# A change to a kernel

A Trainium2 kernel in Tile for eight cores. Each change is traced through the code before it is run; then its result is given, and at the end why.

## The inputs

From the reference program:

~~~python
kernel_name = 'mk_sandwich_d1_jaxref_r8_1c7572'
~~~

The reference program's inputs, by name, type and shape, before any split over the cores:

~~~text
L0_attn_hidden_states: bfloat16 [2, 1024, 128]
L0_attn_W_basis: bfloat16 [64, 128]
L0_attn_W_v: bfloat16 [128, 128]
L0_attn_b_v: bfloat16 [128]
L0_attn_W_o: bfloat16 [128, 128]
L0_attn_b_o: bfloat16 [128]
L0_ffn_gate_w: bfloat16 [64, 128]
L0_ffn_gate_bias: bfloat16 [64]
L0_ffn_Wg: bfloat16 [64, 88, 128]
L0_ffn_Wu: bfloat16 [64, 88, 128]
L0_ffn_Wd: bfloat16 [64, 128, 88]
L0_ffn_Sg: bfloat16 [176, 128]
L0_ffn_Su: bfloat16 [176, 128]
L0_ffn_Sd: bfloat16 [128, 176]
~~~

## The kernel

This version passes the check below.

~~~python
import concourse.bass as bass
from concourse import mybir
from concourse.kernels.custom_comms.operand import get_peer_info
from concourse.libnrt import ArmIdentity
BF = mybir.dt.bfloat16
F32 = mybir.dt.float32
ACT = mybir.ActivationFunctionType
ALU = mybir.AluOpType
AX = mybir.AxisListType
NEG = -1.0e30
EPS = 1e-5
ARMS = 512
EVAC = {1, 3, 5, 8, 10, 11, 13, 14, 16, 17, 19}
POOL_SU = {1, 3, 5}
POOL_R = {1, 3, 5, 7, 9, 11, 13, 15, 17, 19}
def input_shard_spec():
    return {"L0_attn_hidden_states": ("core_a", None, None)}
def kernel(tc, ins, outs):
    with tc.manual_schedule():
        _body(tc, tc.nc, ins, outs[0])
def _body(tc, nc, ins, out):
    x_d = ins["L0_attn_hidden_states"][0].rearrange("(f p n) c -> p f n c", f=2, p=128)
    wg_d = ins["L0_ffn_Wg"][:, :, :].rearrange("e i h -> (e i) h")
    wu_d = ins["L0_ffn_Wu"][:, :, :].rearrange("e i h -> (e i) h")
    wd_d = ins["L0_ffn_Wd"][:, :, :]
    with (
        tc.sbuf_pool(name="const", bufs=1) as cp,
        tc.sbuf_pool(name="work", bufs=1) as wp,
        tc.sbuf_pool(name="ffn", bufs=8) as fp,
        tc.psum_pool(name="ps", bufs=1) as ps,
    ):
        def bank(k, dt=F32, name="b"):
            return ps.tile([128, 512 if dt == F32 else 1024], dt, tag=f"b{k}", name=f"{name}_{k}")
        def wt(shape, dt, name):
            return wp.tile(shape, dt, name=name)
        def ct(shape, dt, name):
            return cp.tile(shape, dt, name=name)
        x_sb = ct([128, 2, 4, 128], BF, "x_sb")
        wb = ct([64, 128], BF, "wb")
        wo = ct([128, 128], BF, "wo")
        wv = ct([128, 128], BF, "wv")
        bv = ct([128, 1], BF, "bv")
        bo = ct([1, 128], BF, "bo")
        gw = ct([64, 128], BF, "gw")
        gb = ct([1, 64], BF, "gb")
        sd = ct([128, 176], BF, "sd")
        wgT = ct([128, 5632], BF, "wgT")
        wuT = ct([128, 5632], BF, "wuT")
        wd = ct([128, 128, 44], BF, "wd")
        sgT = ct([128, 176], BF, "sgT")
        suT = ct([128, 176], BF, "suT")
        zt = ct([128, 256], BF, "zt")
        nc.gpsimd.memset(zt[:], 0.0)
        nc.sync.dma_start(out=x_sb[:, 0], in_=x_d[:, 0])
        nc.scalar.dma_start(out=x_sb[:, 1], in_=x_d[:, 1])
        nc.sync.dma_start(out=wb[:], in_=ins["L0_attn_W_basis"][:, :])
        nc.sync.dma_start(out=wo[:], in_=ins["L0_attn_W_o"][:, :])
        nc.gpsimd.dma_start(out=wv[:], in_=ins["L0_attn_W_v"][:, :])
        nc.gpsimd.dma_start(out=bv[:], in_=ins["L0_attn_b_v"][:].rearrange("(p o) -> p o", o=1))
        nc.gpsimd.dma_start(out=bo[:], in_=ins["L0_attn_b_o"][:].rearrange("(o p) -> o p", o=1))
        nc.sync.dma_start_transpose(out=wgT[:], in_=wg_d)
        nc.sync.dma_start_transpose(out=wuT[:], in_=wu_d)
        nc.sync.dma_start(out=wd[0:128:2], in_=wd_d[:, :, 0:44])
        nc.sync.dma_start(out=wd[1:128:2], in_=wd_d[:, :, 44:88])
        nc.sync.dma_start(out=sd[:], in_=ins["L0_ffn_Sd"][:, :])
        nc.sync.dma_start_transpose(out=sgT[:], in_=ins["L0_ffn_Sg"][:, :])
        nc.sync.dma_start_transpose(out=suT[:], in_=ins["L0_ffn_Su"][:, :])
        j_ve = nc.vector.snap(nc.vector.partition_id() % 4)
        every = [ct([128, 8, 128], BF, f"every{b}") for b in range(2)]
        for b in range(2):
            nc.vector.memset(every[b][:], 0.0)
        epst = ct([128, 1], F32, "epst")
        nc.vector.memset(epst[:], EPS)
        ones = ct([128, 128], BF, "ones")
        nc.vector.memset(ones[:], 1.0)
        halft = ct([128, 1], F32, "halft")
        nc.vector.memset(halft[:], 0.5)
        mhalf = ct([128, 1], F32, "mhalf")
        nc.vector.memset(mhalf[:], -0.5)
        ones1 = ct([1, 128], BF, "ones1")
        nc.vector.memset(ones1[:], 1.0)
        vaug = ct([128, 8, 129], BF, "vaug")
        nc.vector.memset(vaug[:, :, 128:129], 1.0)
        scr = ct([128, 1], F32, "scr")
        nc.scalar.activation(scr[:], epst[:], ACT.Sqrt)
        m_pe = nc.tensor.snap((3 - nc.tensor.partition_id() % 4) * 128)
        ident = ct([128, 128], BF, "ident")
        nc.gpsimd.affine_select(
            out=ident[:], in_=ones[:], pattern=[[-1, 128]], compare_op=ALU.is_equal, fill=0.0,
            base=0, channel_multiplier=1,
        )
        ident32 = ct([128, 128], F32, "ident32")
        wq = ct([128, 7, 128], BF, "wq")
        for a, b, base in ((0, 4, 0), (4, 7, -1)):
            nc.gpsimd.affine_select(
                out=wq[:, a:b, :], in_=zt[:, 0:128].unsqueeze(1).to_broadcast([128, b - a, 128]),
                pattern=[[0, b - a], [-1, 128]], compare_op=ALU.is_ge, fill=NEG, base=base, channel_multiplier=1,
            )
        wq_f = wq[:].rearrange("p n q -> p (n q)")
        mq = wq_f[:, bass.ds(m_pe, 512)]
        nc.gpsimd.dma_start(out=gw[:], in_=ins["L0_ffn_gate_w"][:, :])
        pws = [bank(3)]
        def spin(k, n=256):
            for _ in range(k):
                nc.tensor.matmul(pws[0][:, 0:n], lhsT=zt[:, 0:128], rhs=zt[:, 0:n], start=True, stop=True)
        spin(8)
        pA = bank(1)
        nc.tensor.matmul(pA[:, 0:128], lhsT=wb[:], rhs=wb[:], start=True, stop=True)
        pT = bank(2, BF)
        nc.tensor.transpose(pT[:, 0:128], wo[:], ident[:])
        A_sb = ct([128, 128], BF, "A_sb")
        woT = ct([128, 128], BF, "woT")
        spin(5)
        xn = ct([128, 8, 128], BF, "xn")
        xnT = ct([128, 8, 128], BF, "xnT")
        xqT = ct([128, 256], BF, "xqT")
        xnT_flat = xnT[:].rearrange("p b q -> p (b q)")
        st = [wt([128, 4, 6], F32, f"st{f}") for f in range(2)]
        mv = [wt([128, 4, 2], F32, f"mv{f}") for f in range(2)]
        sdv = [wt([128, 4], F32, f"sdv{f}") for f in range(2)]
        rs = [wt([128, 4], F32, f"rs{f}") for f in range(2)]
        nmr = [wt([128, 4], F32, f"nmr{f}") for f in range(2)]
        def stats(f, n):
            nc.vector.bn_stats(st[f][:, n, :], x_sb[:, f, n, :])
        def aggr(f, n):
            nc.vector.bn_aggr(mv[f][:, n, :], st[f][:, n, :])
        def root(f):
            nc.scalar.activation(sdv[f][:], mv[f][:, :, 1], ACT.Sqrt, bias=epst[:])
        def recip(f):
            nc.vector.reciprocal(rs[f][:], sdv[f][:])
        def negmean(f):
            nc.vector.scalar_tensor_tensor(nmr[f][:], mv[f][:, :, 0], -1.0, rs[f][:], ALU.mult, ALU.mult)
        def norm(f, n, eng):
            o, i = xn[:, f * 4 + n, :], x_sb[:, f, n, :]
            if eng is nc.scalar:
                nc.scalar.activation(o, i, ACT.Identity, scale=rs[f][:, n : n + 1], bias=nmr[f][:, n : n + 1])
            else:
                eng.tensor_scalar(o, i, mv[f][:, n, 0:1], rs[f][:, n : n + 1], ALU.subtract, ALU.mult)
        def turn(f, px, tiles):
            for n in tiles:
                nc.tensor.transpose(px[:, n * 128 : (n + 1) * 128], xn[:, f * 4 + n, :], ident[:])
        cols = {}
        def col(name, b, n=1):
            if (name, b) not in cols:
                cols[name, b] = wt([128, n], F32, f"{name}{b}")
            return cols[name, b]
        xqs = [x_sb[:, b, bass.ds(j_ve, 1), :].rearrange("p o c -> p (o c)") for b in range(2)]
        def ln_x(b):
            nc.vector.tensor_scalar(col("x64", b, 128)[:], xqs[b], 1.0 / 64, None, ALU.mult)
        def ln_y(b):
            nc.vector.tensor_scalar(
                col("vx", b)[:], mv[b][:, bass.ds(j_ve, 1), 1:2].rearrange("p o c -> p (o c)"), EPS, None, ALU.add
            )
        dst0 = xnT[:, 0:4, :].rearrange("p b c -> p (b c)")
        dst1 = xnT[:, 4:8, :].rearrange("p b c -> p (b c)")
        qT = wt([128, 256], BF, "qT")
        M_sb = ct([128, 128], BF, "M_sb")
        bbc = ct([128, 128], F32, "bbc")
        for n in range(4):
            stats(0, n)
        for n in range(4):
            aggr(0, n)
        root(0)
        stats(1, 0)
        stats(1, 1)
        recip(0)
        norm(0, 3, nc.gpsimd)
        stats(1, 2)
        negmean(0)
        stats(1, 3)
        norm(0, 0, nc.scalar)
        nc.scalar.copy(woT[:], pT[:, 0:128])
        for n in range(4):
            aggr(1, n)
        root(1)
        norm(0, 1, nc.vector)
        norm(0, 2, nc.vector)
        nc.gpsimd.dma_start(out=gb[:], in_=ins["L0_ffn_gate_bias"][:].rearrange("(o p) -> o p", o=1))
        nc.scalar.copy(A_sb[:], pA[:, 0:128])
        px0 = bank(5, BF)
        turn(0, px0, (0, 3, 1, 2))
        pM = bank(4)
        nc.tensor.matmul(pM[:, 0:128], lhsT=wv[:], rhs=woT[:], start=True, stop=True)
        pB = bank(2)
        nc.tensor.matmul(pB[:, 0:128], lhsT=bv[:].to_broadcast([128, 128]), rhs=woT[:], start=True, stop=False)
        nc.tensor.matmul(pB[:, 0:128], lhsT=ones1[:], rhs=bo[:], start=False, stop=True)
        recip(1)
        norm(1, 3, nc.gpsimd)
        nc.gpsimd.tensor_copy(ident32[:], ident[:])
        for n in range(3):
            norm(1, n, nc.vector)
        nc.scalar.copy(dst0[:], px0[:, 0:512])
        nc.scalar.copy(M_sb[:], pM[:, 0:128])
        nc.scalar.copy(bbc[:], pB[:, 0:128])
        nc.vector.tensor_copy(xqT[:, 0:128], px0[:, bass.ds(j_ve * 128, 128)])
        pSA = bank(6)
        nc.tensor.matmul(pSA[:], lhsT=ident[:], rhs=mq, start=True, stop=False, skip_group_check=True)
        pSB1 = bank(3)
        nc.tensor.matmul(pSB1[:], lhsT=ident[:], rhs=mq, start=True, stop=False, skip_group_check=True)
        px1 = bank(1, BF)
        turn(1, px1, range(4))
        pQA = bank(4)
        nc.tensor.matmul(pQA[:, 0:128], lhsT=A_sb[:], rhs=xqT[:, 0:128], start=True, stop=True)
        nc.scalar.copy(qT[:, 0:128], pQA[:, 0:128])
        ln_x(0)
        nc.vector.tensor_copy(xqT[:, 128:256], px1[:, bass.ds(j_ve * 128, 128)])
        ln_y(0)
        ln_y(1)
        nc.scalar.copy(dst1[:], px1[:, 0:512])
        nc.scalar.activation(scr[:], epst[:], ACT.Exp)
        def keymask(pS):
            for n in range(4):
                nc.tensor.matmul(
                    pS[:, n * 128 : (n + 1) * 128], lhsT=wq_f[:, bass.ds(m_pe + n * 128, 128)], rhs=ident[:],
                    start=(n == 0), stop=False, skip_group_check=True,
                )
        def scores_t(pS, grp):
            f = 0 if grp < 2 else 1
            qh = 0 if grp == 0 else 1
            for n in range(4):
                nc.tensor.matmul(
                    pS[:, n * 128 : (n + 1) * 128], lhsT=xnT[:, f * 4 + n, :], rhs=qT[:, qh * 128 : (qh + 1) * 128],
                    start=(grp == 1 and n == 0), stop=False, skip_group_check=True,
                )
        def probs(grp, pS):
            qh = 0 if grp == 0 else 1
            nc.tensor.matmul(
                pS[:].rearrange("p (n q) -> p n q", n=4),
                lhsT=negm[:, qh : qh + 1].to_broadcast([128, 128]),
                rhs=ident[:].unsqueeze(1).to_broadcast([128, 4, 128]),
                start=False, stop=True, skip_group_check=True,
            )
        def expo(grp, pS):
            pe = wt([128, 4, 128], BF, f"pe{grp}")
            nc.scalar.activation(pe[:].rearrange("p n q -> p (n q)"), pS[:], ACT.Exp, scale=0.125)
            return pe
        def vproj(f, pV):
            for n in range(4):
                nc.tensor.matmul(
                    pV[:, n * 128 : (n + 1) * 128], lhsT=xnT[:, f * 4 + n, :], rhs=M_sb[:],
                    start=(n == 0), stop=(n == 3), skip_group_check=True,
                )
        def attend(pO, srcs, k, total):
            for pe, base in srcs:
                for n in range(4):
                    nc.tensor.matmul(
                        pO[:, 0:129], lhsT=pe[:, n, :], rhs=vaug[:, base + n, :],
                        start=(k == 0), stop=(k == total - 1),
                    )
                    k += 1
        negm = wt([128, 2], BF, "negm")
        gwc = ct([64, 128], F32, "gwc")
        gsum = wt([64, 2], F32, "gsum")
        mB = wt([128, 2], F32, "mB")
        pS0 = bank(0)
        pQB = bank(7)
        nc.tensor.matmul(pQB[:, 0:128], lhsT=A_sb[:], rhs=xqT[:, 128:256], start=True, stop=True)
        nc.tensor.matmul(pSA[:], lhsT=qT[:, 0:128], rhs=xnT_flat[:, 0:512], start=False, stop=True, skip_group_check=True)
        nc.vector.tensor_copy(qT[:, 128:256], pQB[:, 0:128])
        pSB0 = bank(5)
        nc.tensor.matmul(pSB0[:], lhsT=qT[:, 128:256], rhs=xnT_flat[:, 0:512], start=True, stop=True)
        keymask(pS0)
        nc.tensor.matmul(pSB1[:], lhsT=qT[:, 128:256], rhs=xnT_flat[:, 512:1024], start=False, stop=True, skip_group_check=True)
        pS2 = bank(4)
        keymask(pS2)
        nc.vector.tensor_reduce(negm[:, 0:1], pSA[:], AX.X, ALU.max, negate=True)
        nc.vector.tensor_reduce(mB[:, 0:1], pSB0[:], AX.X, ALU.max)
        nc.vector.tensor_reduce(mB[:, 1:2], pSB1[:], AX.X, ALU.max)
        nc.vector.tensor_reduce(negm[:, 1:2], mB[:], AX.X, ALU.max, negate=True)
        scores_t(pS0, 0)
        probs(0, pS0)
        pe0 = expo(0, pS0)
        pV = [bank(2), bank(6)]
        pS1 = bank(1)
        for f in range(2):
            vproj(f, pV[f])
            nc.vector.tensor_tensor(
                vaug[:, f * 4 : f * 4 + 4, 0:128], pV[f][:].rearrange("p (n c) -> p n c", n=4),
                bbc[:].unsqueeze(1).to_broadcast([128, 4, 128]), ALU.add,
            )
            if f == 0:
                scores_t(pS1, 1)
        nc.scalar.activation(gwc[:], gw[:], ACT.Copy, accum_out=gsum[:, 0:1])
        probs(1, pS1)
        pe1 = expo(1, pS1)
        scores_t(pS2, 2)
        probs(2, pS2)
        pe2 = expo(2, pS2)
        nc.scalar.mul(gsum[:, 1:2], gsum[:, 0:1], -1.0 / 256)
        nc.scalar.activation(gwc[:], gw[:], ACT.Identity, scale=0.5, bias=gsum[:, 1:2])
        nc.scalar.activation(scr[:], epst[:], ACT.Silu)
        pO = [bank(7, name="pO"), bank(3, name="pO")]
        attend(pO[0], [(pe0, 0)], 0, 4)
        ln_x(1)
        attend(pO[1], [(pe1, 0)], 0, 8)
        attend(pO[1], [(pe2, 4)], 4, 8)
        SE = float(EPS ** 0.5)
        hT = ct([128, 256], BF, "hT")
        hTl = ct([128, 256], BF, "hTl")
        x1 = [wt([128, 128], F32, f"x1{b}") for b in range(2)]
        hh = [wt([128, 128], BF, f"hh{b}") for b in range(2)]
        hl = [wt([128, 128], BF, f"hl{b}") for b in range(2)]
        h32 = [wt([128, 128], F32, f"h32{b}") for b in range(2)]
        w = [wt([128, 128], F32, f"w{b}") for b in range(2)]
        def ln_a(b):
            V = nc.vector
            V.bn_stats(col("st1", b, 6)[:], pO[b][:, 0:128])
            V.tensor_scalar(col("es", b)[:], pO[b][:, 128:129], SE, None, ALU.mult)
        def ln_b(b):
            V = nc.vector
            V.bn_aggr(col("mv1", b, 2)[:], col("st1", b, 6)[:])
        def ln_c(b):
            V = nc.vector
            V.scalar_tensor_tensor(
                col("ve1", b)[:], col("es", b)[:], col("es", b)[:], col("mv1", b, 2)[:, 1:2], ALU.mult, ALU.add
            )
            nc.gpsimd.tensor_tensor(col("sd1", b)[:], col("ve1", b)[:], halft[:], ALU.pow)
        def ln_u(b):
            V = nc.vector
            U, mu = pO[b][:, 0:128], col("mv1", b, 2)[:, 0:1]
            V.scalar_tensor_tensor(
                col("ux", b, 128)[:], U, mu, col("x64", b, 128)[:], ALU.subtract, ALU.mult, accum_out=col("cx", b)[:]
            )
        def ln_k(b):
            var = col("mv1", b, 2)[:, 1:2]
            nc.vector.scalar_tensor_tensor(
                col("k0", b)[:], col("ve1", b)[:], col("vx", b)[:], var, ALU.mult, ALU.add
            )
        def ln_v(b):
            nc.vector.scalar_tensor_tensor(
                col("ve2", b)[:], col("cx", b)[:], col("sd1", b)[:], col("k0", b)[:], ALU.mult, ALU.add
            )
            nc.gpsimd.tensor_tensor(col("r2", b)[:], col("ve2", b)[:], mhalf[:], ALU.pow)
        def ln_w(b):
            nc.vector.scalar_tensor_tensor(w[b][:], xqs[b], col("sd1", b)[:], pO[b][:, 0:128], ALU.mult, ALU.add)
        def ln_m(b):
            mx = mv[b][:, bass.ds(j_ve, 1), 0:1].rearrange("p o c -> p (o c)")
            nc.vector.scalar_tensor_tensor(
                col("m2", b)[:], mx, col("sd1", b)[:], col("mv1", b, 2)[:, 0:1], ALU.mult, ALU.add
            )
        def ln_r1(b):
            nc.vector.reciprocal(col("r1", b)[:], col("sd1", b)[:])
        def ln_h(b):
            nc.vector.tensor_scalar(hh[b][:], w[b][:], col("m2", b)[:], col("r2", b)[:], ALU.subtract, ALU.mult)
        def resid(b):
            nc.gpsimd.tensor_scalar(
                x1[b][:], w[b][:], col("mv1", b, 2)[:, 0:1], col("r1", b)[:], ALU.subtract, ALU.mult
            )
        def wide(n, name):
            return wt([128, 2, n], F32, name)
        th2, sc2 = wide(64, "th2"), wide(64, "sc2")
        rw = wt([128, 2, 64, 2], BF, "rw")
        def grp(t):
            return t[:].rearrange("p (g e) -> p g e", g=8)
        def route(b):
            V = nc.vector
            sf, sf2, mk, mr, wsel = (col(n, b, 64) for n in ("sf", "sf2", "mk", "mr", "wsel"))
            m1, m2, gs, t8, gm, v8 = (col(n, b, 8) for n in ("m1", "mm", "gs", "t8", "gm", "v8"))
            ws = col("ws", b)
            yield V.scalar_tensor_tensor(sf[:], th2[:, b, :], 0.5, gbias[:], ALU.mult, ALU.add)
            yield V.tensor_reduce(m1[:], grp(sf), AX.X, ALU.max)
            yield V.match_replace(sf2[:], m1[:], sf[:], NEG)
            yield V.tensor_reduce(m2[:], grp(sf2), AX.X, ALU.max)
            yield V.tensor_tensor(gs[:], m1[:], m2[:], ALU.add)
            yield V.max(t8[:], gs[:])
            yield V.tensor_tensor(gm[:], gs[:], t8[:, 3:4].to_broadcast([128, 8]), ALU.is_ge)
            yield V.tensor_tensor(grp(mk), grp(sf), gm[:].unsqueeze(2).to_broadcast([128, 8, 8]), ALU.mult)
            yield V.max(v8[:], mk[:])
            yield V.match_replace(mr[:], v8[:], mk[:], NEG)
            yield V.scalar_tensor_tensor(wsel[:], mr[:], 0.5 * NEG, sc2[:, b, :], ALU.is_le, ALU.mult, accum_out=ws[:])
            yield V.tensor_scalar(ws[:], ws[:], 1e-20, None, ALU.add)
            yield V.reciprocal(ws[:], ws[:])
            yield V.tensor_scalar(
                rw[:, b], wsel[:].unsqueeze(2).to_broadcast([128, 64, 2]), ws[:], 2.5, ALU.mult, ALU.mult
            )
        gbias = ct([128, 64], F32, "gbias")
        gwT = ct([128, 64], F32, "gwT")
        pG = bank(0)
        nc.tensor.matmul(pG[:, 0:64], lhsT=ones1[:], rhs=gb[:], start=True, stop=True)
        pT2 = bank(5)
        nc.tensor.transpose(pT2[:, 0:64], gwc[:], ident32[0:64, 0:64])
        nc.scalar.activation(gbias[:], pG[:, 0:64], ACT.Identity, bias=halft[:])
        nc.scalar.copy(gwT[:], pT2[:, 0:64])
        wT = ct([128, 2, 128], F32, "wT")
        pW = [bank(1), bank(4)]
        pL = [bank(0), bank(5)]
        pH = [bank(2, BF, "pH"), None]
        def turn_w(b):
            nc.tensor.transpose(pW[b][:, 0:128], w[b][:], ident32[:])
            nc.scalar.copy(wT[:, b, :], pW[b][:, 0:128])
        def logits(b):
            nc.tensor.matmul(pL[b][:, 0:64], lhsT=wT[:, b, :], rhs=gwT[:], start=True, stop=True)
        def tanh(b):
            nc.scalar.activation(th2[:, b, :], pL[b][:, 0:64], ACT.Tanh, scale=col("r2", b)[:])
        def turn_h(b):
            nc.tensor.transpose(pH[b][:, 0:128], hh[b][:], ident[:])
        def put_h(b):
            nc.vector.tensor_copy(hT[:, b * 128 : (b + 1) * 128], pH[b][:, 0:128])
        pws[0] = bank(6)
        spin(8)
        ln_a(0)
        ln_b(0)
        ln_c(0)
        ln_u(0)
        ln_a(1)
        ln_k(0)
        ln_b(1)
        ln_c(1)
        ln_v(0)
        ln_u(1)
        ln_k(1)
        ln_w(0)
        turn_w(0)
        ln_v(1)
        ln_w(1)
        spin(2)
        turn_w(1)
        logits(0)
        ln_m(0)
        ln_m(1)
        ln_h(0)
        turn_h(0)
        tanh(0)
        ln_h(1)
        ln_r1(0)
        ln_r1(1)
        put_h(0)
        pH[1] = bank(7, BF, "pH")
        turn_h(1)
        put_h(1)
        logits(1)
        tanh(1)
        for b in range(2):
            nc.gpsimd.tensor_scalar(sc2[:, b, :], th2[:, b, :], 0.5, 0.5, ALU.mult, ALU.add)
        ring = [0]
        def nxt():
            k = ring[0] % 6
            ring[0] += 1
            return k
        def gate_up(u):
            pg = bank(nxt(), name="pg")
            pu = bank(nxt(), name="pu")
            for pp, wT, sT in ((pg, wgT, sgT), (pu, wuT, suT)):
                for ci in range(2):
                    lhsT = wT[:, 2 * u + ci : 5632 : 44] if u < 22 else sT[:, ci * 48 : ci * 48 + 128]
                    nc.tensor.matmul(pp[:, ci * 256 : (ci + 1) * 256], lhsT=lhsT, rhs=hT[:], start=True, stop=True)
            s = fp.tile([128, 512], BF, name="s")
            h0 = wt([128, 512], BF, f"h0_{u}")
            nc.scalar.activation(s[:], pg[:], ACT.Silu)
            if u in EVAC:
                ub = fp.tile([128, 512], BF, name="ub")
                nc.scalar.copy(ub[:], pu[:])
                todo[u] = [(nc.gpsimd if u in POOL_SU else nc.vector, h0[:], s[:], ub[:])]
            else:
                todo[u] = [(nc.vector, h0[:], s[:], pu[:])]
            return h0
        todo = {}
        def mult(u):
            for eng, o, a, b in todo.pop(u):
                eng.tensor_tensor(o, a, b, ALU.mult)
        hids = {}
        def weigh(u):
            if u == 22:
                hids[u] = h0s[u]
                return
            hids[u] = wt([128, 512], BF, f"hid_{u}")
            eng = nc.gpsimd if u in POOL_R else nc.vector
            eng.tensor_tensor(
                hids[u][:].rearrange("p (a t) -> p a t", a=2), h0s[u][:].rearrange("p (a t) -> p a t", a=2), R2f, ALU.mult
            )
        h0s = {}
        def unit(u):
            h0s[u] = gate_up(u)
            mult(u)
        ring[0] = 3
        rts = [route(0), route(1)]
        def steps(seq):
            for b in seq:
                next(rts[b], None)
        resid(0)
        resid(1)
        h0s[0] = gate_up(0)
        steps((0, 0, 1, 0, 1, 0, 1, 0))
        mult(0)
        unit(1)
        steps((1, 0) * 4)
        unit(2)
        unit(3)
        steps((1, 0) * 4)
        unit(4)
        steps((1, 0, 1, 1, 1))
        unit(5)
        unit(6)
        h0s[7] = gate_up(7)
        PRE = 8
        pR = bank(7)
        for b in range(2):
            nc.tensor.matmul(
                pR[:, b * 128 : (b + 1) * 128], lhsT=rw[:, b].rearrange("p e f -> p (e f)"), rhs=ident[:],
                start=True, stop=True,
            )
        R2 = ct([128, 256], BF, "R2")
        nc.scalar.copy(R2[:], pR[:, 0:256])
        R2f = R2[:].unsqueeze(1).to_broadcast([128, 2, 256])
        weigh(1)
        weigh(0)
        mult(7)
        weigh(2)
        order = list(range(PRE, 23))
        full = list(range(21)) + [22, 21]
        po = []
        sdT = ct([128, 2, 128], BF, "sdT")
        def down(u, blks=(0, 1)):
            for blk in blks:
                for ci in range(2):
                    nc.tensor.matmul(
                        po[blk][:, 0:128],
                        lhsT=hids[u][:, ci * 256 + blk * 128 : ci * 256 + (blk + 1) * 128],
                        rhs=wd[:, :, 2 * u + ci] if u < 22 else sdT[:, ci, :],
                        start=(u == full[0] and ci == 0), stop=(u == full[-1] and ci == 1),
                    )
        nd = 0
        nw = 3
        for i, u in enumerate(order):
            if u == 15:
                pT3 = bank(nxt(), BF)
                nc.tensor.transpose(pT3[:, 0:128], sd[:, 0:128], ident[:])
                nc.tensor.transpose(pT3[:, 128:256], sd[:, 48:176], ident[:])
                nc.scalar.copy(sdT[:].rearrange("p a c -> p (a c)"), pT3[:, 0:256])
                nc.gpsimd.memset(sdT[0:64, 1, :], 0.0)
                nc.gpsimd.memset(sdT[64:80, 1, :], 0.0)
            h0s[u] = gate_up(u)
            if u == 22:
                mult(u)
            for _ in range(2):
                if nw < min(PRE + i, 22):
                    weigh(nw)
                    nw += 1
            if u < 22:
                mult(u)
            if i >= 1:
                if not po:
                    po.extend([bank(6, name="po"), bank(7, name="po")])
                for _ in range(1):
                    if nd < nw - 1 and nd < 18:
                        down(full[nd])
                        nd += 1
        while nw < 22:
            weigh(nw)
            nw += 1
        weigh(22)
        for u in full[nd:21]:
            down(u)
        for blk in range(2):
            for u in full[21:]:
                down(u, (blk,))
        ov = out[:, :, :].rearrange("b (f p n) c -> p f b (n c)", f=2, p=128)
        nc.scalar.activation(scr[:], epst[:], ACT.Sqrt)
        pbs = [po[b][:, 0:128] for b in range(2)]
        y = [col("y", b, 128) for b in range(2)]
        mine = [ct([128, 128], BF, f"mine{b}") for b in range(2)]
        def fin_s(b):
            nc.vector.bn_stats(col("stf", b, 6)[:], pbs[b])
        def fin_a(b):
            nc.vector.bn_aggr(col("mvf", b, 2)[:], col("stf", b, 6)[:])
            nc.scalar.activation(col("sdf", b)[:], col("mvf", b, 2)[:, 1:2], ACT.Sqrt, bias=epst[:])
        def fin_y(b):
            nc.vector.tensor_scalar(y[b][:], pbs[b], col("mvf", b, 2)[:, 0:1], None, ALU.subtract)
        def fin_r(b):
            nc.vector.reciprocal(col("rf", b)[:], col("sdf", b)[:])
        def fin_o(b):
            nc.vector.scalar_tensor_tensor(mine[b][:], y[b][:], col("rf", b)[:], x1[b][:], ALU.mult, ALU.add)
        fin_s(0)
        fin_a(0)
        fin_s(1)
        fin_y(0)
        fin_r(0)
        fin_a(1)
        fin_o(0)
        fin_y(1)
        fin_r(1)
        fin_o(1)
        place = {}
        for k in range(ARMS):
            a = ArmIdentity(k, n=ARMS)
            place[a.node_id_4, a.logical] = a.pa
        with tc.collective(replica_groups=[list(range(8))], shared_outs=[every[0][:], every[1][:]], sems=2) as cc:
            for arm in tc.SwitchCoreId([mybir.EngineType.Pool], n=ARMS):
                rank = arm.logical % 8
                first = arm.logical - rank
                to = place[arm.node_id_4, first]
                hop = get_peer_info(arm.pa, to)
                for b in range(2):
                    cc.remote_dma(
                        every[b][:, rank, :], mine[b][:], remote_sem=cc.sems[b], pid=hop.peer_pid,
                        routing_id=hop.peer_routing_id, dma_engine_mask=hop.peer_dma_mask,
                    )
                if rank == 0:
                    total = sum(
                        get_peer_info(place[arm.node_id_4, first + r], to).peer_dma_mask.bit_count() for r in range(8)
                    )
                    for b in range(2):
                        cc.wait_inc(cc.sems[b], total, acquire=[every[b][:]])
        for b in range(2):
            eng = nc.sync if b == 0 else nc.scalar
            eng.dma_start(out=ov[:, b], in_=every[b][:].rearrange("p (b n) c -> p b (n c)", b=2))
~~~

## The check

Each version is built for the chip and then run in the instruction-level simulator with its race detector on. The run must end, and the outputs must be finite and agree with the reference within bounds. A version can fail by a data race, a semaphore race, a deadlock, NaN or inf, wrong values, a read of memory that it has not written, or a refusal by the build. The simulator fills memory that was never written with NaN and refuses most reads of bytes that still belong to an earlier tile. Tile gives a tile its slot at its first write; tiles of one tag take their slots in the order in which the code first writes them, while other ready work may be reordered; a deadlock over slots is found when the kernel is built.

## Change 1, to the kernel above

~~~diff
--- before.py
+++ after.py
@@ -1,3 +1,4 @@
+from contextlib import ExitStack
 import concourse.bass as bass
 from concourse import mybir
 from concourse.kernels.custom_comms.operand import get_peer_info
@@ -10,9 +11,9 @@
 NEG = -1.0e30
 EPS = 1e-5
 ARMS = 512
-EVAC = {1, 3, 5, 8, 10, 11, 13, 14, 16, 17, 19}
-POOL_SU = {1, 3, 5}
-POOL_R = {1, 3, 5, 7, 9, 11, 13, 15, 17, 19}
+EVAC = {0, 2, 5, 7, 9}
+POOL_SU = {0, 2}
+POOL_R = {1, 3, 5, 7, 9}
 def input_shard_spec():
     return {"L0_attn_hidden_states": ("core_a", None, None)}
 def kernel(tc, ins, outs):
@@ -26,9 +27,10 @@
     with (
         tc.sbuf_pool(name="const", bufs=1) as cp,
         tc.sbuf_pool(name="work", bufs=1) as wp,
-        tc.sbuf_pool(name="ffn", bufs=8) as fp,
-        tc.psum_pool(name="ps", bufs=1) as ps,
+        ExitStack() as outer,
     ):
+        front = ExitStack()
+        ps = front.enter_context(tc.psum_pool(name="ps", bufs=1))
         def bank(k, dt=F32, name="b"):
             return ps.tile([128, 512 if dt == F32 else 1024], dt, tag=f"b{k}", name=f"{name}_{k}")
         def wt(shape, dt, name):
@@ -67,8 +69,6 @@
         nc.sync.dma_start_transpose(out=suT[:], in_=ins["L0_ffn_Su"][:, :])
         j_ve = nc.vector.snap(nc.vector.partition_id() % 4)
         every = [ct([128, 8, 128], BF, f"every{b}") for b in range(2)]
-        for b in range(2):
-            nc.vector.memset(every[b][:], 0.0)
         epst = ct([128, 1], F32, "epst")
         nc.vector.memset(epst[:], EPS)
         ones = ct([128, 128], BF, "ones")
@@ -187,6 +187,8 @@
         recip(1)
         norm(1, 3, nc.gpsimd)
         nc.gpsimd.tensor_copy(ident32[:], ident[:])
+        for b in range(2):
+            nc.gpsimd.memset(every[b][:], 0.0)
         for n in range(3):
             norm(1, n, nc.vector)
         nc.scalar.copy(dst0[:], px0[:, 0:512])
@@ -432,68 +434,105 @@
         tanh(1)
         for b in range(2):
             nc.gpsimd.tensor_scalar(sc2[:, b, :], th2[:, b, :], 0.5, 0.5, ALU.mult, ALU.add)
+        front.close()
+        ps2 = outer.enter_context(tc.psum_pool(name="ps2", bufs=1))
         ring = [0]
-        def nxt():
-            k = ring[0] % 6
+        def double():
+            k = ring[0] % 3
             ring[0] += 1
-            return k
-        def gate_up(u):
-            pg = bank(nxt(), name="pg")
-            pu = bank(nxt(), name="pu")
-            for pp, wT, sT in ((pg, wgT, sgT), (pu, wuT, suT)):
+            return ps2.tile([128, 1024], F32, tag=f"d{k}", name=f"d_{k}")
+        def single(k, dt=F32):
+            return ps2.tile([128, 512 if dt == F32 else 1024], dt, tag=f"s{k}", name=f"s_{k}")
+        def fill(pp, wT, sT, u, at):
+            for ci in range(2):
+                lhsT = wT[:, 2 * u + ci : 5632 : 44] if u < 22 else sT[:, ci * 48 : ci * 48 + 128]
+                o = at * 512 + ci * 256
+                nc.tensor.matmul(pp[:, o : o + 256], lhsT=lhsT, rhs=hT[:], start=True, stop=True)
+        def members(p):
+            return (2 * p, 2 * p + 1) if p < 11 else (22,)
+        def ft(p, name):
+            return wt([128, 512 * len(members(p))], BF, f"{name}_{p}")
+        gt, ut, st_, h0s, ubs, hids = {}, {}, {}, {}, {}, {}
+        def gate(p, halves=False):
+            gt[p] = double()
+            st_[p] = ft(p, "s")
+            n = 512 * len(members(p))
+            for a, u in enumerate(members(p)):
+                fill(gt[p], wgT, sgT, u, a)
+                if halves:
+                    nc.scalar.activation(
+                        st_[p][:, a * 512 : (a + 1) * 512], gt[p][:, a * 512 : (a + 1) * 512], ACT.Silu
+                    )
+            if not halves:
+                nc.scalar.activation(st_[p][:], gt[p][:, 0:n], ACT.Silu)
+        def up(p):
+            ut[p] = double()
+            for a, u in enumerate(members(p)):
+                fill(ut[p], wuT, suT, u, a)
+            if p in EVAC:
+                ubs[p] = ft(p, "ub")
+                nc.scalar.copy(ubs[p][:], ut[p][:, 0 : 512 * len(members(p))])
+        def mult(p):
+            n = 512 * len(members(p))
+            h0s[p] = ft(p, "h0")
+            eng = nc.gpsimd if p in POOL_SU else nc.vector
+            eng.tensor_tensor(h0s[p][:], st_[p][:], ubs[p][:] if p in EVAC else ut[p][:, 0:n], ALU.mult)
+            if p == 11:
+                hids[p] = h0s[p]
+        def weigh(p):
+            hids[p] = ft(p, "hid")
+            if p in POOL_R:
+                for a in range(2):
+                    sl = slice(a * 512, (a + 1) * 512)
+                    nc.gpsimd.tensor_tensor(
+                        hids[p][:, sl].rearrange("p (a t) -> p a t", a=2),
+                        h0s[p][:, sl].rearrange("p (a t) -> p a t", a=2), R2f[:, 0:2], ALU.mult,
+                    )
+            else:
+                nc.vector.tensor_tensor(
+                    hids[p][:].rearrange("p (a t) -> p a t", a=4), h0s[p][:].rearrange("p (a t) -> p a t", a=4),
+                    R2f, ALU.mult,
+                )
+        full = list(range(22)) + [22]
+        po = []
+        sdT = ct([128, 2, 128], BF, "sdT")
+        def down(u, blks=(0, 1)):
+            p, a = (u // 2, u % 2) if u < 22 else (11, 0)
+            for blk in blks:
                 for ci in range(2):
-                    lhsT = wT[:, 2 * u + ci : 5632 : 44] if u < 22 else sT[:, ci * 48 : ci * 48 + 128]
-                    nc.tensor.matmul(pp[:, ci * 256 : (ci + 1) * 256], lhsT=lhsT, rhs=hT[:], start=True, stop=True)
-            s = fp.tile([128, 512], BF, name="s")
-            h0 = wt([128, 512], BF, f"h0_{u}")
-            nc.scalar.activation(s[:], pg[:], ACT.Silu)
-            if u in EVAC:
-                ub = fp.tile([128, 512], BF, name="ub")
-                nc.scalar.copy(ub[:], pu[:])
-                todo[u] = [(nc.gpsimd if u in POOL_SU else nc.vector, h0[:], s[:], ub[:])]
-            else:
-                todo[u] = [(nc.vector, h0[:], s[:], pu[:])]
-            return h0
-        todo = {}
-        def mult(u):
-            for eng, o, a, b in todo.pop(u):
-                eng.tensor_tensor(o, a, b, ALU.mult)
-        hids = {}
-        def weigh(u):
-            if u == 22:
-                hids[u] = h0s[u]
-                return
-            hids[u] = wt([128, 512], BF, f"hid_{u}")
-            eng = nc.gpsimd if u in POOL_R else nc.vector
-            eng.tensor_tensor(
-                hids[u][:].rearrange("p (a t) -> p a t", a=2), h0s[u][:].rearrange("p (a t) -> p a t", a=2), R2f, ALU.mult
-            )
-        h0s = {}
-        def unit(u):
-            h0s[u] = gate_up(u)
-            mult(u)
-        ring[0] = 3
+                    o = a * 512 + ci * 256 + blk * 128
+                    nc.tensor.matmul(
+                        po[blk][:, 0:128], lhsT=hids[p][:, o : o + 128],
+                        rhs=wd[:, :, 2 * u + ci] if u < 22 else sdT[:, ci, :],
+                        start=(u == full[0] and ci == 0), stop=(u == full[-1] and ci == 1),
+                    )
+        nd = [0]
+        def downs(k):
+            for u in full[nd[0] : nd[0] + k]:
+                down(u)
+            nd[0] += k
         rts = [route(0), route(1)]
         def steps(seq):
             for b in seq:
                 next(rts[b], None)
+        gate(0, halves=True)
+        up(0)
+        steps((0, 0, 1, 0, 1, 0, 1, 0, 1, 0, 1, 0))
+        mult(0)
+        gate(1)
+        up(1)
         resid(0)
+        steps((1, 0, 1, 0))
+        mult(1)
+        gate(2)
+        up(2)
+        steps((1, 0) * 6)
+        mult(2)
+        gate(3)
+        up(3)
+        mult(3)
         resid(1)
-        h0s[0] = gate_up(0)
-        steps((0, 0, 1, 0, 1, 0, 1, 0))
-        mult(0)
-        unit(1)
-        steps((1, 0) * 4)
-        unit(2)
-        unit(3)
-        steps((1, 0) * 4)
-        unit(4)
-        steps((1, 0, 1, 1, 1))
-        unit(5)
-        unit(6)
-        h0s[7] = gate_up(7)
-        PRE = 8
-        pR = bank(7)
+        pR = single(1)
         for b in range(2):
             nc.tensor.matmul(
                 pR[:, b * 128 : (b + 1) * 128], lhsT=rw[:, b].rearrange("p e f -> p (e f)"), rhs=ident[:],
@@ -501,58 +540,65 @@
             )
         R2 = ct([128, 256], BF, "R2")
         nc.scalar.copy(R2[:], pR[:, 0:256])
-        R2f = R2[:].unsqueeze(1).to_broadcast([128, 2, 256])
+        R2f = R2[:].unsqueeze(1).to_broadcast([128, 4, 256])
+        gate(4)
+        up(4)
         weigh(1)
         weigh(0)
+        mult(4)
+        gate(5)
+        up(5)
+        po.extend([single(0), single(1)])
+        weigh(2)
+        mult(5)
+        downs(2)
+        gate(6)
+        weigh(3)
+        downs(1)
+        up(6)
+        weigh(4)
+        mult(6)
+        downs(2)
+        gate(7)
+        weigh(5)
+        downs(1)
+        up(7)
         mult(7)
-        weigh(2)
-        order = list(range(PRE, 23))
-        full = list(range(21)) + [22, 21]
-        po = []
-        sdT = ct([128, 2, 128], BF, "sdT")
-        def down(u, blks=(0, 1)):
-            for blk in blks:
-                for ci in range(2):
-                    nc.tensor.matmul(
-                        po[blk][:, 0:128],
-                        lhsT=hids[u][:, ci * 256 + blk * 128 : ci * 256 + (blk + 1) * 128],
-                        rhs=wd[:, :, 2 * u + ci] if u < 22 else sdT[:, ci, :],
-                        start=(u == full[0] and ci == 0), stop=(u == full[-1] and ci == 1),
-                    )
-        nd = 0
-        nw = 3
-        for i, u in enumerate(order):
-            if u == 15:
-                pT3 = bank(nxt(), BF)
-                nc.tensor.transpose(pT3[:, 0:128], sd[:, 0:128], ident[:])
-                nc.tensor.transpose(pT3[:, 128:256], sd[:, 48:176], ident[:])
-                nc.scalar.copy(sdT[:].rearrange("p a c -> p (a c)"), pT3[:, 0:256])
-                nc.gpsimd.memset(sdT[0:64, 1, :], 0.0)
-                nc.gpsimd.memset(sdT[64:80, 1, :], 0.0)
-            h0s[u] = gate_up(u)
-            if u == 22:
-                mult(u)
-            for _ in range(2):
-                if nw < min(PRE + i, 22):
-                    weigh(nw)
-                    nw += 1
-            if u < 22:
-                mult(u)
-            if i >= 1:
-                if not po:
-                    po.extend([bank(6, name="po"), bank(7, name="po")])
-                for _ in range(1):
-                    if nd < nw - 1 and nd < 18:
-                        down(full[nd])
-                        nd += 1
-        while nw < 22:
-            weigh(nw)
-            nw += 1
-        weigh(22)
-        for u in full[nd:21]:
-            down(u)
+        downs(2)
+        gate(8)
+        weigh(6)
+        downs(1)
+        up(8)
+        mult(8)
+        downs(1)
+        gate(9)
+        weigh(7)
+        downs(1)
+        up(9)
+        mult(9)
+        downs(1)
+        gate(10)
+        weigh(8)
+        downs(1)
+        up(10)
+        mult(10)
+        pT3 = ps2.tile([128, 2048], BF, tag="d%d" % (ring[0] % 3), name="pT3")
+        ring[0] += 1
+        nc.tensor.transpose(pT3[:, 0:128], sd[:, 0:128], ident[:])
+        nc.tensor.transpose(pT3[:, 128:256], sd[:, 48:176], ident[:])
+        nc.scalar.copy(sdT[:].rearrange("p a c -> p (a c)"), pT3[:, 0:256])
+        nc.vector.memset(sdT[0:64, 1, :], 0.0)
+        nc.vector.memset(sdT[64:80, 1, :], 0.0)
+        gate(11)
+        weigh(9)
+        downs(1)
+        up(11)
+        mult(11)
+        weigh(10)
+        full = full[0 : nd[0]] + [u for u in full[nd[0] :] if u not in (20, 21)] + [20, 21]
+        downs(19 - nd[0])
         for blk in range(2):
-            for u in full[21:]:
+            for u in full[19:]:
                 down(u, (blk,))
         ov = out[:, :, :].rearrange("b (f p n) c -> p f b (n c)", f=2, p=128)
         nc.scalar.activation(scr[:], epst[:], ACT.Sqrt)
@@ -572,8 +618,8 @@
             nc.vector.scalar_tensor_tensor(mine[b][:], y[b][:], col("rf", b)[:], x1[b][:], ALU.mult, ALU.add)
         fin_s(0)
         fin_a(0)
+        fin_y(0)
         fin_s(1)
-        fin_y(0)
         fin_r(0)
         fin_a(1)
         fin_o(0)
~~~

### Trace

1. The hunks in order.
   - Imports: `ExitStack`.
   - Constants: `EVAC`, `POOL_SU` and `POOL_R` now count pairs of units.
   - Pools: `ffn` goes; `ps` is opened through `front`.
   - Head: the `every` memsets leave the vector queue, and reappear on gpsimd after the `ident32` copy.
   - FFN: `front.close()`, then pool `ps2` with tags d0..d2 ([128,1024] F32) and s0, s1; functions `gate`, `up`, `mult`, `weigh`, `downs` by pair; new `steps` sequences for `route`; `resid` calls moved.
   - Tail of FFN: `R2f` gets 4 groups, a hand-written pair schedule follows, `sdT` memsets move to vector, `full` is rebuilt.
   - End: `fin_y(0)` goes before `fin_s(1)`.

2. `every`. The memsets write all of [128,8,128] for both b on gpsimd, which has an SBUF path. The next access is the collective, which is traced after `mine` is complete and names both tiles in `shared_outs`. The bytes are still written before the only local reads, the last two DMAs. Nothing between touches `every`. Closed.

3. PSUM space. One d tile is 1024 x 4 = 4096 bytes, two banks; three make six banks. s0 and s1 are one bank each. The total is 8 of 8, possible only because `front.close()` precedes it. Does any old bank get used later? The last `ps` reads are `put_h` and `tanh`, both above the close; `resid` and `route` read `w`, `th2`, `sc2`, `gbias`, all SBUF. No `spin` follows. Closed.

4. SBUF growth. Old: `s` and `ub` 8 x 1 KiB each, `h0` 23 KiB, `hid` 22 KiB, 61 KiB together. New: `s` 23, `h0` 23, `hid` 22, `ub` 5 x 2 = 10, 78 KiB. The large constants (three weights of 11264 bytes each, and a few 2 KiB tiles) leave ample room in the roughly 208 KiB that the Trainium skill's SBUF page gives as usable.

5. Operands. `fill` writes 256 columns at `at * 512 + ci * 256`: 0, 256, 512, 768; each stays within one 2 KiB bank, and both `start=True` groups in a bank are single matmuls, so nothing is lost. Silu reads 1024 columns over two banks; the Trainium skill's page on advanced engine details states that one instruction may read several PSUM banks. Does gpsimd ever get PSUM? `POOL_SU` {0,2} lies inside `EVAC` {0,2,5,7,9}, so it reads `ubs`. The vector product takes one SBUF and one PSUM input. `weigh` on gpsimd uses `R2f[:, 0:2]`, [128,2,256], matching its half slices. Closed.

6. Ring of d slots by hand. gate0 d0, up0 d1, gate1 d2, up1 d0, gate2 d1, up2 d2, gate3 d0. up1's reader is `mult(1)`, issued before `gate(2)`, so d0 is free at gate3. gate5 takes d1 from up3, read by `mult(3)`; gate6 takes d0 from up4, read by `mult(4)` earlier; gate8 d1 from up6 after `mult(6)`; gate10 d2 from up8 after `mult(8)`. After 22 tiles, pT3 takes 22 % 3 = d1 from up9, which is copied out inside `up(9)`. gate11 takes d2, up11 d0 from up10 after `mult(10)`. s1 holds pR until the R2 copy, before `po[1]` is written. No cycle.

7. Down order. `downs` adds 2,1,2,1,2,1,1,1,1,1,1, giving nd = 14. u=8 needs pair 4, weighed before; u=10 needs pair 5, weighed before; u=12 needs pair 6, weighed before; u=13 is again pair 6. The rebuilt `full` is 0..19, 22, 20, 21. `downs(5)` does 14..18, then per blk 19, 22, 20, 21. Start is at 0, stop at 21, and the closures see the new `full`. All 23 units occur once per block. Closed.

8. `sdT`: vector memsets on partitions 0:64 and 64:80 after the scalar copy, zeroing the 80 duplicated columns of the second chunk; same region as before.

9. Routing. Does every step of both generators run? The yields in `route` are: sf, m1, sf2, m2, gs, t8, gm, mk, v8, mr, wsel, `ws` add, `ws` reciprocal, `rw`. That is 14, and the k-th `next` issues the k-th instruction.
   - `(0, 0, 1, 0, 1, 0, 1, 0, 1, 0, 1, 0)`: seven for 0, five for 1.
   - `(1, 0, 1, 0)`: nine and seven.
   - `(1, 0) * 6`: fifteen and thirteen.
   Route 0 runs out harmlessly through `next(rts[b], None)`. Route 1 stops after its thirteenth, the reciprocal.

10. Is there another `steps` call? After `mult(2)` come `gate(3)`, `up(3)`, `mult(3)`, `resid(1)`, then `pR`. None. The old sequence gave b=0 5+4+4+1 = 14 and b=1 3+4+4+4 = 15, so it did complete route 1; the fourth call `steps((1, 0, 1, 1, 1))` went with the removed block.

11. Consequence. The fourteenth instruction of route 1, `rw[:, b]` with b=1, is never issued. `rw = wt([128, 2, 64, 2], BF, "rw")` has no memset and no other writer, so its second half is never written, though the tile has its slot from route 0's write. The pR loop takes `lhsT=rw[:, b]` for b=1 and multiplies it by `ident`. No SBUF pool has been released, and `wp` gives each name its own place, so those bytes hold no earlier tile: they hold the simulator's NaN fill. NaN times 0 is NaN, so pR columns 128:256 become NaN throughout. The scalar copy puts them in `R2`; `weigh` multiplies every pair's second token block; `down` with blk=1 accumulates them into `po[1]`; bn_stats and `fin_o(1)` carry them to `mine[1]`, `every[1]` and the output.

12. Remaining: `fin_y(0)` before `fin_s(1)` needs `mvf` of b=0 from `fin_a(0)`, already issued; both only read `po`. `resid(0)` and `resid(1)` use `r1` and `w`, long complete, and precede `fin_o`. Closed.

13. Weighing. Space, slots, down order and engine legality hold. The one fault is the missing fourteenth step of route 1, certain on every schedule. It is a read of never-written bytes, but the bytes belong to the live tile `rw` and are NaN, so it should show as NaN in pR and then in the output for token block 1. A direct refusal of the unwritten read is the lesser alternative.

Verdict before the run: it produces NaN or inf (chance of passing: 3 in 100).

### Result

The version read memory that it had not written, or went out of bounds.

~~~text
concourse.bass_interp.WorkerFailure: Worker process crashed during simulation: 1 (exit code 1), 2 (exit code 1), 3 (exit code 1), 4 (exit code 1), 5 (exit code 1), 6 (exit code 1), 7 (exit code 1), 8 (exit code 1)
Worker 1 raised RuntimeError: Attempt to read data for sbuf tensor rw_365 (id: 70) accessed memory that's uninitialized
(The other workers' errors are in this exception's `raised`, and on stderr.)
~~~

## Trying a fix

Steps 9 to 11 found it. `rw_365` (id: 70) is the tile `rw`; the uninitialized bytes are `rw[:, 1]`, read as `lhsT` for `pR`. Worker 1's error matches route 1 stopping at instruction 13 of 14. One more step for route 1 is needed before `pR`.

~~~diff
--- before.py
+++ after.py
@@ -527,5 +527,5 @@
         gate(2)
         up(2)
-        steps((1, 0) * 6)
+        steps((1, 0) * 6 + (1,))
         mult(2)
         gate(3)
~~~

The counts become fifteen calls for route 0 and fourteen for route 1, so both halves of `rw` are written before the `pR` loop. No tile is added, and PSUM stays at 8 banks. The added vector instruction reads only `wsel` and `ws`, both already written. Recounted d slots, down order and `sdT` hold. The remaining risk is a second fault in the later pair schedule or the collective, which the crash hid. Chance of passing: 88 in 100.

The patched version passed the check.

The run confirms that both halves of `rw` are now written before `pR` reads them, and that no second fault stood behind the crash in the simulator; the patched version was not run on a chip. The patch cures the fault: route 1 computes its weights. It gives up no part of the change. A separate `steps((1,))` anywhere between that call and the `pR` loop would serve too. The change's other hunks passed only together, so none is proven alone.

## Why change 1 failed

The rule that decides is the check's: a plain matmul's read of SBUF that the version has not written is refused at the read itself, even inside a live tile whose other half is written. What protected these lines before was the fourth call, `steps((1, 0, 1, 1, 1))`, which carried route 1 past its last yield.

By the code, a chip would be harmed too: the routing weights of token block 1 would be whatever bytes lay in SBUF, and they scale that block through `R2` (not run).

The trace in hindsight. The cause was found, but the predicted manner of failure was not: the run stopped at the read, where the trace ranked NaN first. Step 1 is wrong, without effect, to list `downs` as working by pair: it calls `down(u)` once per unit, as step 7 counts it. Step 5 is false, without effect, in "The vector product takes one SBUF and one PSUM input": for pairs 5, 7 and 9, which are in `EVAC` but not in `POOL_SU`, the vector engine reads `st_` and `ubs`, both in SBUF. Steps 9 and 10 decided it, and their counts hold.

Step 11 is false in "pR columns 128:256 become NaN throughout": the simulator raised at the read of `rw`, so no such product was formed, and the chain that step 11 draws from there to the output did not happen either. Its "every pair's" is also too wide: `weigh` is called for pairs 0 to 10, while `mult(11)` sets `hids[11]` to `h0s[11]` without `R2`. Step 13 is false in "should show as NaN in pR and then in the output" and in calling refusal "the lesser alternative"; refusal is what occurred.

The patched version, which differs by one line, bears out the closings on space, slots and down order as far as the simulator goes.

To carry over. When a hand-interleaved schedule of generators is rewritten, count the `next` calls per generator against its yields, since `next(..., None)` hides an excess, and here nothing flagged the shortfall until the unwritten slice was read.
